# A change to a kernel

A Trainium2 kernel in raw Bass. Each change is traced through the code before it is run; then its result is given, and at the end why.

## The inputs

From the reference program:

~~~python
kernel_name = 'mk_pixart_seq_d1_seqx_r2_222b25'
~~~

The reference program's inputs, by name, type and shape:

~~~text
x: float32 [16, 256, 512]
cond_1024: float32 [16, 512]
ctx_1024: float32 [16, 256, 512]
L0_xcond_ln1_w: float32 [1024, 512]
L0_xcond_ln1_b: float32 [1024]
L0_xcond_ln2_w: float32 [1024, 512]
L0_xcond_ln2_b: float32 [1024]
L0_xcond_ln3_w: float32 [1024, 512]
L0_xcond_ln3_b: float32 [1024]
L0_xcond_qkv_w: float32 [1536, 512]
L0_xcond_sa_out_w: float32 [512, 512]
L0_xcond_q_w: float32 [512, 512]
L0_xcond_k_w: float32 [512, 512]
L0_xcond_v_w: float32 [512, 512]
L0_xcond_ca_out_w: float32 [512, 512]
L0_xcond_ffn_w1: float32 [2048, 512]
L0_xcond_ffn_b1: float32 [2048]
L0_xcond_ffn_w2: float32 [512, 2048]
L0_xcond_ffn_b2: float32 [512]
~~~

## The kernel

This version passes the check below. Parts that the changes do not touch are left out, as marked.

~~~python
from contextlib import ExitStack
import concourse.bass as bass
import numpy as np
from concourse import mybir
F32 = mybir.dt.float32
F32R = mybir.dt.float32r
ACT = mybir.ActivationFunctionType
ALU = mybir.AluOpType
AX = mybir.AxisListType
P = 128
EPS = 1e-5
ROPE_BASE = 10000.0
# ... lines 13 to 19 stand in the diff
BY_ACT = 2
NE = 3
def stage_order(B):
    N = 2 * B
    places = {}
    def put(place, *step):
        places.setdefault(place, []).append(step)
    def weight_rows(place, rows, gap, lead):
        for n, row in enumerate(rows):
            put(place + gap * n - lead, "w_load", *row)
            put(place + gap * n, "w_high", *row)
            put(place + gap * n + LOW, "w_low", *row)
    def layer_rows(layer, m):
        return [(layer, m, c) for c in range(KC)]
    def spread(first, count, units):
        last = {}
        for n, unit in enumerate(units):
            place = first + n * count // len(units)
            put(place, *unit)
            last[unit[:4]] = place
        return last
    def project(m, i, t):
        return [("project", m, i, t, c) for c in range(KC)]
    def turns(last):
        for step, place in last.items():
            put(place + 5, "rope_high", *step[1:])
            put(place + 7, "rope_low", *step[1:])
            put(place + 7, "spill", *step[1:])
    def shares(*stretches):
        last = {}
        for first, count, units in stretches:
            last.update(spread(first, count, units))
        return last
    for i in range(-1, N):
# ... lines 54 to 60 left out
        if ahead < N + 2:
# ... lines 62 to 66 left out
            for half in range(2):
                put(x_place + 3 * half, "turn_x", ahead, half)
                put(x_place + 2 + 3 * half, "x_high", ahead, half)
                put(x_place + 4 + 3 * half, "x_low", ahead, half)
        if ahead < N:
            if ahead >= B:
                put(p - 10, "ctx_load", ahead)
# ... lines 74 to 80 stand in the diff
                turns(shares((p + 46, 12, q[:4]), (p + 74, 10, q[4:])))
                shares((p + 96, 12, v[:4]), (p + 110, 14, v[4:]))
# ... lines 83 to 123 stand in the diff
            put(place + n, kind, G)
    rows = {m: layer_rows(0, m) for m in MATS}
    for c, row in enumerate(rows["o"]):
# ... lines 127 to 133 stand in the diff
            yield ("x_load", 0)
    for row in rows["k"]:
        yield ("w_load", *row)
    for row in rows["q"]:
# ... lines 138 to 143 left out
    def split(m, cs, after=None):
# ... lines 145 to 150 left out
        for kind in ("rope_high", "rope_low", "spill"):
# ... lines 152 to 158 left out
    for half in range(2):
        yield ("turn_x", 0, half)
    for half in range(2):
# ... lines 162 to 168 left out
    early = [step for place in sorted(places) if place < -24 for step in places.pop(place)]
    turns_of_x = ("turn_x", "x_high", "x_low")
    yield from project("k", 0, 0)
    yield from (step for step in early if step[0] in ("stats", "norm"))
    yield from project("q", 0, 0)
    yield from (step for step in early if step[0] == "scale")
# ... lines 175 to 185 stand in the diff
    for place in sorted(place for place in places if place < 0):
        yield from places.pop(place)
    for t in range(T):
        yield from project("v", 0, t)
    HEADS = 16 * N
    for n in range(HEADS + LAG + 6):
# ... lines 192 to 203 left out
    yield ("store", N - 1)
def block_kernel(nc, x, condT, ctxT, lnT, lnb, attnT, w1T, b1, w2T, b2, cos, sin, pick, ident_in, x1, x2, out):
    B, L, D = x.shape
    H = 2 * pick.shape[1]
    HD = D // H
    HALF = HD // 2
    F = b1.shape[1] * P
    HG = H // 2
# ... lines 212 to 218 stand in the diff
    nth = {}
    for step in order:
        kinds[step[0]] = kinds.get(step[0], 0) + 1
        nth[step] = kinds[step[0]]
    products, raw_turn = {}, {}
    for step in order:
        if step[0] == "project" and step[4] == KC - 1:
            products[step[1:4]] = len(products) + 1
# ... lines 227 to 231 left out
    for m, i, t in products:
# ... lines 233 to 235 left out
            sums[i, t] = len(sums) + 1
    NW = 4
# ... lines 238 to 244 stand in the diff
        else:
            continue
        slot_loads[slot] += 1
        raw_turn[step] = (slot, slot_loads[slot])
    raw_before, held = {}, {}
    for step in order:
        if step in raw_turn:
            slot = raw_turn[step][0]
# ... lines 253 to 255 left out
    for step in order:
# ... lines 257 to 261 left out
    NB = 3
    score_users = [step for step in order if step[0] in ("scores", "weigh", "max_turn", "mix")]
    score_turn = {step: n for n, step in enumerate(score_users)}
    NS = 5
    with ExitStack() as whole:
        turned = {m: nc.dram_tensor(f"{m}_turned", (2, D, 2, L), F32, kind="Internal").ap() for m in "qk"}
        def sem(name):
            return whole.enter_context(nc.semaphore(name))
        def keep(name, shape, dt=F32):
            return whole.enter_context(nc.sbuf_tensor(name, shape, dt))
        ident = keep("ident", [P, P])
# ... lines 273 to 289 left out
        w_split = sem("w_split")
        with ExitStack() as stage:
            def sb(name, shape, dt=F32):
                return stage.enter_context(nc.sbuf_tensor(name, shape, dt))
            w_raw = sb("w_raw", [P, NW, D])
# ... lines 295 to 301 stand in the diff
            mv = sb("mv", [P, T, 2])
            rstd_in = sb("rstd_in", [P, T])
            rstd = sb("rstd", [P, T])
            xT = sb("xT", [P, KC, L])
            (x_hi, ctx_hi), (x_lo, ctx_lo) = ([both[:, n, :, :] for n in range(2)] for both in (xx_hi, xx_lo))
            rope_c = [sb(f"rope_c{n}", [P, 2, L]) for n in range(2)]
# ... lines 308 to 323 stand in the diff
            o_lo = sb("o_lo", [P, KC, L], F32R)
            def psum(name, n):
                return stage.enter_context(nc.psum_tensor(name, [P, n, 512], F32))
            ps_s = psum("ps_s", NS)
            ps_g = psum("ps_g", NB)
            prob_row = prob.rearrange("p n t l -> p (n t l)")
            first_mods = [[prob_row[:, (KC * h + c) * D:(KC * h + c + 1) * D] for c in range(KC)] for h in range(2)]
            first_in = [[sem(f"first_mod_in{h}{part}") for part in range(2)] for h in range(2)]
# ... lines 332 to 342 stand in the diff
                                 "max_turned", "weigh_done", "mix_done", "rows_used"))
            mod_copied = sem("mod_copied")
            w_hi_done, x_full, x_hi_done, ctx_hi_done, rot_hi_done, v_done, maxes_copied, exp_done, total_done, log_done, o_hi_done = (
                sem(n) for n in ("w_hi_done", "x_full", "x_hi_done", "ctx_hi_done", "rot_hi_done", "v_done",
                                 "maxes_copied", "exp_done", "total_done", "log_done", "o_hi_done"))
# ... lines 348 to 360 stand in the diff
                return w[:, row, :].rearrange("p (s h d) -> p h s d", s=2, d=HALF)
            def bank(step):
                return bank_turn[step] % NB
# ... lines 364 to 382 left out
            def score_bank(step):
                return score_turn[step] % NS
# ... lines 385 to 400 left out
            def raw_row(layer, m, c):
                if (layer, m) == (0, "q"):
                    return first_q[c], first_q_in[c], 16
                slot, loads = raw_turn["w_load", layer, m, c]
# ... lines 405 to 424 left out
            def attention_tensor(eng):
                for step in order:
# ... lines 427 to 437 left out
                    elif kind == "mod":
# ... lines 439 to 442 left out
                        for c in range(KC):
                            if n:
                                slot, loads = raw_turn["mod_load", n, h, c]
# ... lines 446 to 450 left out
                            ins = eng.matmul(ps_g[c * 2 * B:(c + 1) * 2 * B, bank(step), :], cond_sb[:, c * B:(c + 2) * B], row,
                                             start=True, stop=True)
                        ins.then_inc(mod_done, 1)
                    elif kind == "mod_turn":
# ... lines 455 to 458 left out
                        for k in range(KC):
                            ins = eng.transpose(ps_g[:, bank(step), k * P:(k + 1) * P], mod_parts[n][:, k * P:(k + 1) * P], ident[:, :])
                        ins.then_inc(mod_turned, 1)
                    elif kind == "turn_x":
                        i, half = step[1:]
                        eng.wait_ge(x_normed, T * (i + 1))
                        for c in range(2):
                            for t in range(T):
                                k = 2 * half + c
                                ins = eng.transpose(ps_g[:, bank(step), c * L + t * P:c * L + (t + 1) * P],
                                                    xn[:, t, k * P:(k + 1) * P], ident[:, :])
                        ins.then_inc(x_turned, 1)
                    elif kind == "early":
                        row, j = 2 * step[1], step[2]
                        eng.wait_ge(w_split, nth["w_low", "ffn", row, 0])
                        for k in range(KC):
                            if k % 2 == 0:
                                eng.wait_ge(x_low_done, nth["x_low", N_ITEMS + j, k // 2])
                            for n, (w, xx) in enumerate(((w_hi, xx_hi), (w_lo, xx_hi), (w_hi, xx_lo))):
                                ins = eng.matmul(ps_g[:, bank(step), 0:L], w[:, row, k * P:(k + 1) * P], xx[:, j, k, :],
                                                 start=k == 0 and n == 0, stop=k == KC - 1 and n == 2)
                        ins.then_inc(early_done, 1)
                    elif kind == "project":
# ... lines 482 to 486 left out
                        eng.wait_ge(w_split, nth["w_low", layer, m, c])
                        hi, lo = sides(m, i)
                        for j, (a, w) in enumerate(((hi, w_hi), (hi, w_lo), (lo, w_hi))):
                            if m in "vo":
                                ins = eng.matmul(ps_g[:, b, :], a[:, c, t * P:(t + 1) * P], w[:, row, :],
                                                 start=c == 0 and j == 0, stop=c == KC - 1 and j == 2)
                                continue
                            for s in range(2):
                                ins = eng.matmul(ps_g[:, b, s * L:(s + 1) * L], w[:, row, (T * s + t) * P:(T * s + t + 1) * P], a[:, c, :],
                                                 start=c == 0 and j == 0 and s == 0, stop=c == KC - 1 and j == 2, skip_group_check=True)
# ... lines 497 to 529 stand in the diff
                        i, g = divmod(G, 2)
                        b = score_bank(step)
                        eng.wait_ge(exp_done, HG * (G + 1))
                        if g == 0:
                            eng.wait_ge(v_done, values[i, 1])
                        for c in (2 * g, 2 * g + 1):
                            cols = slice((c % 2) * L, (c % 2 + 1) * L)
                            for k in range(T):
                                for j in range(OH):
                                    n = OH * (KC * i + c) + j
                                    ins = eng.matmul(ps_s[j * HD:(j + 1) * HD, b, cols],
                                                     v_sb[i % NV][:, k, c * P + j * HD:c * P + (j + 1) * HD],
                                                     prob[:, n % NP, k, :], start=k == 0, stop=k == T - 1)
# ... lines 543 to 550 stand in the diff
                    kind = step[0]
                    if kind == "w_high":
                        layer, m, c = step[1:]
                        raw, loaded, value = raw_row(layer, m, c)
                        row = m if layer == "ffn" else MATS.index(m) * KC + c
                        eng.wait_ge(loaded, value)
                        if layer == 1:
                            used = nth["project", m, B - 1, 1, c] - products[m, B - 1, 1]
                            if c == KC - 1:
                                eng.wait_ge(product_done, products[m, B - 1, 1])
# ... lines 561 to 574 left out
                    elif kind == "turn_x":
# ... lines 576 to 584 left out
                        for c in range(2):
                            k = 2 * half + c
                            ins = eng.activation(xT[:, k, :], ps_g[:, bank(step), c * L:(c + 1) * L], ACT.Identity,
                                                 bias=gb[:, layer, KC + k, b:b + 1], scale=gb[:, layer, k, b:b + 1])
                        ins.then_inc(x_full, 1)
                    elif kind == "x_high":
                        i, half = step[1:]
                        eng.wait_ge(x_full, nth[step])
                        if i >= 2 and half == 0:
                            eng.wait_ge(product_done, x_users(i))
                        ks = slice(2 * half, 2 * half + 2)
                        eng.activation(sides("q", i)[0][:, ks, :], xT[:, ks, :], ACT.Copy).then_inc(x_hi_done, 1)
                    elif kind == "ctx_split":
                        i = step[1]
                        eng.wait_ge(ctx_in, 16 * (i - B + 1))
                        before, readers = (i - 1, "kv") if i > B else (i - 2, "qkv")
                        eng.wait_ge(product_done, max(products[m, before, t] for m in readers for t in range(T)))
# ... lines 602 to 614 stand in the diff
                        if n > NT:
# ... lines 616 to 645 stand in the diff
                        if n >= NP:
                            eng.wait_ge(mix_done, (n - NP) // OH + 1)
                        eng.activation(prob[:, n % NP, :, :].rearrange("p t l -> p (t l)"), ps_s[:, score_bank(step), :],
                                       ACT.Exp).then_inc(exp_done, 1)
                    elif kind == "o_split":
                        G = step[1]
                        i, g = divmod(G, 2)
                        eng.wait_ge(mix_done, 2 * (G + 1))
                        if i and g == 0:
                            eng.wait_ge(product_done, products["o", i - 1, 1])
                        eng.activation(o_hi[:, 2 * g:2 * g + 2, :], ps_s[:, score_bank(("mix", G)), :].rearrange("p (c l) -> p c l", l=L),
                                       ACT.Copy).then_inc(o_hi_done, 1)
                eng.preload_act_table_set("gelu_and_others")
            def attention_vector(eng):
# ... lines 660 to 662 left out
                for step in order:
# ... lines 664 to 686 left out
                    elif kind == "mod_add":
# ... lines 688 to 691 left out
                        mine = gb[:, n, h * KC:(h + 1) * KC, :]
                        of_chunk = ps_g[:, bank(("mod_turn", n, h)), :].rearrange("p (k c b) -> p k b c", c=KC, b=2 * B)
                        before = ln_b[:, n, h * KC:(h + 1) * KC].unsqueeze(2).broadcast_to([P, KC, B])
                        eng.tensor_reduce(mine, of_chunk[:, :, 0:B, :], AX.X, ALU.add).then_inc(mod_summed, 1)
                        eng.wait_ge(mod_summed, nth[step])
                        if h == 0:
                            eng.scalar_tensor_tensor(mine, mine, 1.0, before, ALU.add, ALU.add).then_inc(mod_added, 1)
                        else:
                            eng.tensor_tensor(mine, mine, before, ALU.add).then_inc(mod_added, 1)
                    elif kind == "w_low":
                        layer, m, c = step[1:]
                        raw = raw_row(layer, m, c)[0]
                        row = m if layer == "ffn" else MATS.index(m) * KC + c
# ... lines 705 to 716 stand in the diff
                        b = bank(("project", m, i, t, 0))
                        if n == 1:
                            eng.wait_ge(small_in["cos"], 16)
                            eng.wait_ge(small_in["sin"], 16)
                        eng.wait_ge(product_done, products[m, i, t])
                        if n > 2:
                            eng.wait_ge(rot_lo_done, n - 2)
                        pair = ps_g[:, b, :].rearrange("p (s l) -> p s l", s=2)
                        eng.tensor_tensor(rope_c[n % 2][:, :, :], pair, cos_sb[:, :].unsqueeze(1).broadcast_to([P, 2, L]),
                                          ALU.mult).then_inc(cos_done, 1)
                        if n > 1:
# ... lines 728 to 733 stand in the diff
                        if t == 0:
                            eng.wait_ge(res_in, 16 * (i + 1))
                        eng.tensor_tensor(res[:, t, :], ps_g[:, bank(("project", "o", i, t, 0)), :], res[:, t, :],
                                          ALU.add).then_inc(res_added, 1)
                    elif kind == "early":
                        c, j = step[1:]
                        eng.wait_ge(early_done, nth[step])
                        eng.tensor_copy(early_hidden(c)[:, j * L:(j + 1) * L], ps_g[:, bank(step), 0:L]).then_inc(early_kept, 1)
                    elif kind == "scores":
                        n = step[1]
# ... lines 744 to 765 stand in the diff
                        eng.wait_ge(o_hi_done, G + 1)
                        chunks = slice(2 * (G % 2), 2 * (G % 2) + 2)
                        eng.tensor_tensor(o_lo[:, chunks, :], ps_s[:, score_bank(("mix", G)), :].rearrange("p (c l) -> p c l", l=L),
                                          o_hi[:, chunks, :].bitcast(F32), ALU.subtract).then_inc(o_lo_done, 1)
                    elif kind == "turn_x" and step[1] >= BY_ACT:
                        i, half = step[1:]
                        layer, b = divmod(i, B)
                        if half == 0:
                            eng.wait_ge(mod_added, nth["mod_add", layer, 1])
                            if i < B or i >= N_ITEMS:
                                eng.wait_ge(x_low_done, nth["x_low", i - 1, 1])
                            else:
                                eng.wait_ge(ctx_low_done, 2 * (i - B + 1))
                        eng.wait_ge(x_turned, nth[step])
                        for c in range(2):
                            k = 2 * half + c
# ... lines 782 to 792 stand in the diff
                    kind = step[0]
                    if kind == "norm":
                        i = step[1]
                        eng.wait_ge(norm_var, i + 1)
                        if i:
                            eng.wait_ge(x_normed, T * i)
                        eng.tensor_tensor(rstd[:, :], rstd_in[:, :], neg_half[:, 0:T], ALU.pow).then_inc(rstd_done, 1)
                    elif kind == "x_low":
# ... lines 801 to 804 left out
                        eng.tensor_tensor(lo[:, ks, :], xT[:, ks, :], hi[:, ks, :].bitcast(F32), ALU.subtract).then_inc(x_low_done, 1)
# ... lines 806 to 825 left out
            def attention_sync(eng):
# ... lines 827 to 834 left out
                for step in order:
# ... lines 836 to 840 left out
                    elif kind == "mod_load":
# ... lines 842 to 848 left out
                        slot = raw_turn[step][0]
# ... lines 850 to 855 left out
                    elif kind == "w_load":
                        layer, m, c = step[1:]
                        slot = raw_turn[step][0]
                        if left := raw_left(step):
                            eng.wait_ge(*left)
                        if layer == "ffn":
                            eng.dma_start(hidden_view(m, w_raw[:, slot, :]), hidden_row(m)).then_inc(raw_in[slot], 16)
                        else:
                            eng.dma_start(w_raw[:, slot, :],
                                          attnT[layer, MATS.index(m), c * P:(c + 1) * P, :]).then_inc(raw_in[slot], 16)
                    elif kind == "ctx_load":
                        i = step[1]
                        eng.wait_ge(x_low_done, nth["x_low", i - 1, 1])
                        eng.dma_start(xT[:, :, :], ctxT[i - B].rearrange("(c p) l -> p c l", p=P)).then_inc(ctx_in, 16)
                    elif kind == "spill":
# ... lines 871 to 877 stand in the diff
                        eng.wait_ge(rot_lo_done, n)
                        eng.dma_start(out_to[1], rot_lo[:, n % NT, :, :].bitcast(F32)).then_inc(spilled[m][t], 16)
# ... lines 880 to 902 stand in the diff
                        if i:
                            eng.wait_ge(x_out, 16 * i)
                        eng.dma_start(res[:, :, :], (x1 if layer else x)[b].rearrange("(t p) d -> p t d", p=P)).then_inc(res_in, 16)
                    elif kind == "store":
                        i = step[1]
                        layer, b = divmod(i, B)
# ... lines 909 to 916 left out
        with ExitStack() as stage:
            def sb(name, shape, dt=F32):
                return stage.enter_context(nc.sbuf_tensor(name, shape, dt))
# ... lines 920 to 922 left out
            PER = U // L
            PAIRS = FC // 2
            W_PLACE = {1: 0, 2: 1, 4: 2, 5: 3, 6: 4, 7: 5, 3: 6}
            X_PLACE = {n: n - 1 for n in range(1, 8)}
# ... lines 927 to 929 left out
            X_ORDER = (1, 2, 3, 7, 5, 6, 4)
# ... lines 931 to 934 left out
            NR = 4
# ... lines 936 to 955 left out
            ps_y = stage.enter_context(nc.psum_tensor("ps_y", [P, UT, 512], F32))
            ps_h = stage.enter_context(nc.psum_tensor("ps_h", [P, 4, 512], F32))
# ... lines 958 to 1038 left out
            def bank(p, n):
                return BANK[n] if n in BANK else 3 * (p % 2)
# ... lines 1041 to 1054 left out
            def turned(u, j, half):
                return 2 * (PER * (u - 1) + j) + half + 1
            def hidden_tensor(eng):
                ahead = pairs_begun = 0
                for step in hidden:
                    if step[0] == "turn":
# ... lines 1061 to 1068 left out
                        for c in range(2):
                            for t in range(T):
                                k = 2 * half + c
                                ins = eng.transpose(ps_h[:, 2, c * L + t * P:c * L + (t + 1) * P], xn[:, t, k * P:(k + 1) * P], ident[:, :])
                        ins.then_inc(fx_turned, 1)
                    elif step[0] == "up":
# ... lines 1075 to 1082 left out
                        for j, (w, xx, k) in enumerate(products_of):
                            ins = eng.matmul(ps_h[:, c % 2, :].rearrange("p (j l) -> p j l", l=L), w[:, k * P:(k + 1) * P], xx[:, :, k, :],
# ... lines 1085 to 1429 left out
def kernel(x, cond_1024, ctx_1024, L0_xcond_ln1_w, L0_xcond_ln1_b, L0_xcond_ln2_w, L0_xcond_ln2_b,
# ... lines 1431 to 1435 left out
    B, L, D = a["x"].shape
    half = 16
    cos, sin = rope_tables(L, half)
# ... lines 1439 to 1456 left out
        "pick": np.tile(np.eye(D // (2 * half) // 2, dtype=np.float32), (2, 1)),
# ... lines 1458 to 1461 left out
    ins = [nc.dram_tensor(f"in_{n}", v.shape, mybir.dt.from_np(v.dtype), kind="ExternalInput").ap() for n, v in arrays.items()]
# ... lines 1463 to 1467 left out
~~~

## The check

Each version is built for the chip and then run in the instruction-level simulator with its race detector on. The run must end, and the outputs must be finite and agree with the reference within bounds. A version can fail by a data race, a semaphore race, a deadlock, NaN or inf, wrong values, a read of memory that it has not written, or a refusal by the build. The simulator fills memory that was never written with NaN and refuses most reads of bytes that still belong to an earlier tile.

## Change 1, to the kernel above

~~~diff
--- before.py
+++ after.py
@@ -13,7 +13,7 @@
 MATS = "qkvo"
 KC = 4
 T = 2
-LAG = 8
+LAG = 13
 WARM_START, WARM_X = 14, 14
 LOW = 5
 EARLY = 8
@@ -74,7 +74,7 @@
                 put(p + 6, "ctx_split", ahead)
             k, q, v = (project(m, ahead, 0) + project(m, ahead, 1) for m in "kqv")
             if ahead < B:
-                turns(shares((p + 29, 6, k[:4]), (p + 46, 7, k[4:])))
+                turns(spread(p + 29, 13, k))
                 spread(p + 66, 11, v)
             elif ahead == N - 1:
                 turns(shares((p + 29, 7, k[:4]), (p + 60, 12, k[4:])))
@@ -83,41 +83,37 @@
             else:
                 turns(spread(p + 18, 11, k))
                 if ahead == B:
-                    spread(p + 46, 7, v)
+                    spread(p + 51, 7, v)
                 else:
-                    shares((p + 29, 6, v[:4]), (p + 46, 7, v[4:]))
+                    spread(p + 29, 13, v)
             if ahead < N - 1:
-                turns(spread(p + 53, 13, q))
+                turns(spread(p + 42, 13, q))
         if i >= 1:
-            put(p + (14 if i == N - 1 else 20), "res_load", i - 1)
-            spread(p + 37, 9, [("project", "o", i - 1, t, c) for cs in (range(KC - 1), (KC - 1,)) for t in range(T) for c in cs])
-            put(p + 48, "store", i - 1)
+            put(p + 32, "res_load", i - 1)
+            spread(p + 55, 9, [("project", "o", i - 1, t, c) for cs in (range(KC - 1), (KC - 1,)) for t in range(T) for c in cs])
+            put(p + 66, "store", i - 1)
         if i == N - 1:
-            put(p + 52, "res_load", i)
+            put(p + 68, "res_load", i)
             for c in range(KC - 1):
-                spread(p + (58, 66, 83)[c], 6, [("project", "o", i, t, c) for t in range(T)])
+                spread(p + (73, 81, 98)[c], 6, [("project", "o", i, t, c) for t in range(T)])
         if i == N - 1:
             for j, begins in enumerate(((28, 31, 34), (49, 56, 86))):
                 for c in range(NE):
                     put(p + begins[c], "early", c, j)
         if i == B - 2:
-            weight_rows(p + 6, layer_rows(1, "k"), 3, 8)
-            weight_rows(p + 19, layer_rows(1, "q"), 3, 8)
-            weight_rows(p + 31, layer_rows(1, "v"), 3, 8)
+            weight_rows(p, layer_rows(1, "k"), 4, 7)
+            weight_rows(p + 16, layer_rows(1, "q"), 4, 7)
+            weight_rows(p + 32, layer_rows(1, "v"), 4, 7)
         if i == B:
-            weight_rows(p + 48, layer_rows(1, "o"), 3, 8)
+            weight_rows(p + 66, layer_rows(1, "o"), 4, 7)
         if i == N - 2:
-            weight_rows(p + 45, [("ffn", k, 0) for k in (0, 2, 4, 1, 3, 5, 6, 7)], 5, 15)
+            weight_rows(p + 45, [("ffn", k, 0) for k in (0, 2, 4, 1, 3, 5, 6, 7)], 5, 10)
     for G in range(2 * N):
-        for half in range(2):
-            put(24 * G + 12 * half + 12, "log", G, half)
-            put(24 * G + 12 * half + 13, "max_split", G, half)
-            put(24 * G + 12 * half + 19, "max_turn", G, half)
-            put(24 * G + 12 * half + 20, "max_copy", G, half)
-            put(24 * G + 12 * half + 23, "max_spread", G, half)
-        if G:
-            put(24 * G - 20, "stack", "k", G)
-            put(24 * G - 17, "stack", "q", G)
+        for n, kind in ((24, "log"), (25, "max_split"), (30, "max_turn"), (31, "max_copy"), (32, "max_rows")):
+            put(24 * G + n, kind, G)
+    for quad in range(2, 4 * N):
+        put(12 * quad - 20, "stack", "k", quad)
+        put(12 * quad - 17, "stack", "q", quad)
     for G in range(2 * N):
         place = 3 * (8 * G + LAG + 9) + 2
         for n, kind in enumerate(("mix", "o_split", "o_low")):
@@ -127,7 +123,7 @@
         put(4 * c + 4, "w_high", *row)
         put(4 * c + 4 + LOW, "w_low", *row)
     yield ("warm", WARM_START)
-    yield ("pick",)
+    yield ("ones",)
     for h in range(2):
         yield ("mod_load", 0, h, None)
         if h == 0:
@@ -175,11 +171,13 @@
     yield from rotated("k", 0)
     yield from project("k", 0, 1)
     yield from rotated("q", 0)
-    yield ("stack", "k", 0)
+    for quad in range(2):
+        yield ("stack", "k", quad)
     yield from (step for step in early if step[0] in turns_of_x)
     yield from project("q", 0, 1)
     yield from rotated("k", 1)
-    yield ("stack", "q", 0)
+    for quad in range(2):
+        yield ("stack", "q", quad)
     yield from split("v", range(KC), "o")
     yield from rotated("q", 1)
     yield ("b1_load",)
@@ -212,7 +210,7 @@
     FC = F // P
     ROWS = 3 * HD
     OH = 4
-    MROWS = ROWS + 2 * OH
+    MROWS = ROWS + 2
     N_ITEMS = 2 * B
     order = list(stage_order(B))
     kinds = {}
@@ -238,7 +236,7 @@
     slot_loads, turn = [0] * NW, 0
     for step in order:
         if step[0] == "w_load":
-            slot = turn % NW
+            slot = turn % (NW if turn < 3 * KC else NW - 1)
             turn += 1
         elif step[0] == "mod_load" and step[1]:
             slot = step[3]
@@ -295,7 +293,6 @@
             ln_b = sb("ln_b", [P, 3, 2 * KC])
             cond_sb = sb("cond_sb", [P, (KC + 1) * B])
             cos_sb = sb("cos_sb", [P, L])
-            pick_sb = sb("pick_sb", [P, OH])
             sin_sb = sb("sin_sb", [P, L])
             xn = sb("xn", [P, T, D])
             stats = sb("stats", [P, T, 6])
@@ -308,16 +305,17 @@
             rope_s = sb("rope_s", [P, 2, L])
             NT = 2
             rot_hi, rot_lo = (sb(f"rot_{part}", [P, NT, 2, L], F32R) for part in ("hi", "lo"))
-            NG = 3
-            qT = sb("qT", [MROWS, NG, HG, L], F32R)
-            kT = sb("kT", [MROWS, NG, HG, L], F32R)
+            NQ = 6
+            qT = sb("qT", [MROWS, NQ, OH, L], F32R)
+            kT = sb("kT", [MROWS, NQ, OH, L], F32R)
             NV = 3
             v_sb = [sb(f"v_sb{n}", [P, T, D]) if n == (N_ITEMS - 1) % NV else v_kept[(N_ITEMS - 2 - n) % NV == 0] for n in range(NV)]
             neg_max = [sb(f"neg_max{n}", [P, T, HG]) for n in range(2)]
             total = [sb(f"total{n}", [P, T, HG]) for n in range(2)]
-            log_sb = [sb(f"log_sb{n}", [P, T, OH]) for n in range(2)]
-            shift = sb("shift", [P, T, OH])
-            max_parts = sb("max_parts", [P, T, MROWS])
+            log_sb = sb("log_sb", [P, T, HG])
+            shift = sb("shift", [P, T, HG])
+            max_parts = sb("max_parts", [P, T, ROWS])
+            max_rows = [w_raw[0:2 * HG, NW - 1, n * L:(n + 1) * L] for n in range(2)]
             NP = 10
             prob = sb("prob", [P, NP, T, L])
             o_hi = sb("o_hi", [P, KC, L], F32R)
@@ -332,11 +330,12 @@
             first_q = [v_sb[1 + c // 2][:, c % 2, :] for c in range(KC)]
             first_q_in = [sem(f"first_q_in{c}") for c in range(KC)]
             mod_parts = [prob_row[:, 2 * KC * D:(2 * KC + 1) * D], w_raw[:, 0, :], w_raw[:, 0, :]]
-            small_in = {name: sem(f"{name}_in") for name in ("cond", "lnb", "ident", "pick", "cos", "sin")}
+            small_in = {name: sem(f"{name}_in") for name in ("cond", "lnb", "ident", "cos", "sin")}
             x_in, res_in, ctx_in = (sem(n) for n in ("x_in", "res_in", "ctx_in"))
             raw_in = [sem(f"raw_in{n}") for n in range(NW)]
             spilled = {m: [sem(f"spilled_{m}{t}") for t in range(T)] for m in "qk"}
-            stack_in = {m: [sem(f"stack_{m}{n}") for n in range(2)] for m in "qk"}
+            stack_in = {m: [sem(f"stack_{m}{n}") for n in range(4)] for m in "qk"}
+            max_rows_in = [sem(f"max_rows_in{n}") for n in range(2)]
             STACKS = {"q": 2, "k": 3}
             mod_done, mod_turned, x_turned, product_done, scores_done, max_turned, weigh_done, mix_done, rows_used = (
                 sem(n) for n in ("mod_done", "mod_turned", "x_turned", "product_done", "scores_done",
@@ -348,13 +347,13 @@
             parts_cleared = sem("parts_cleared")
             cond_padded = sem("cond_padded")
             early_done, early_kept = sem("early_done"), sem("early_kept")
-            constants_set, picked, mod_summed, mod_added, norm_stats, norm_means, norm_var, x_normed, x_low_done, ctx_low_done = (
-                sem(n) for n in ("constants_set", "picked", "mod_summed", "mod_added", "norm_stats", "norm_means", "norm_var",
+            constants_set, ones_set, mod_summed, mod_added, norm_stats, norm_means, norm_var, x_normed, x_low_done, ctx_low_done = (
+                sem(n) for n in ("constants_set", "ones_set", "mod_summed", "mod_added", "norm_stats", "norm_means", "norm_var",
                                  "x_normed", "x_low_done", "ctx_low_done"))
             cos_done, rope_taken, max_done, shift_done, max_hi_done, max_split, o_lo_done, res_added = (
                 sem(n) for n in ("cos_done", "rope_taken", "max_done", "shift_done", "max_hi_done",
                                  "max_split", "o_lo_done", "res_added"))
-            rstd_done, rope_added, rot_lo_done, maxes_spread = (sem(n) for n in ("rstd_done", "rope_added", "rot_lo_done", "maxes_spread"))
+            rstd_done, rope_added, rot_lo_done = (sem(n) for n in ("rstd_done", "rope_added", "rot_lo_done"))
             def by_halves(w, row, m):
                 if m not in ("q", "k"):
                     return w[:, row, :]
@@ -497,33 +496,32 @@
                         ins.then_inc(product_done if c == KC - 1 else rows_used, 1)
                     elif kind == "scores":
                         n = step[1]
-                        G, j = divmod(n, HG)
+                        quad, j = divmod(n, OH)
                         if j == 0:
                             for m in "kq":
-                                eng.wait_ge(stack_in[m][G % 2], 16 * STACKS[m] * (G // 2 + 1))
+                                eng.wait_ge(stack_in[m][quad % 4], 16 * STACKS[m] * (quad // 4 + 1))
                         for t in range(T):
-                            ins = eng.matmul(ps_s[:, score_bank(step), t * L:(t + 1) * L], qT[0:ROWS, G % NG, j, t * P:(t + 1) * P],
-                                             kT[0:ROWS, G % NG, j, :], start=True, stop=True)
+                            ins = eng.matmul(ps_s[:, score_bank(step), t * L:(t + 1) * L], qT[0:ROWS, quad % NQ, j, t * P:(t + 1) * P],
+                                             kT[0:ROWS, quad % NQ, j, :], start=True, stop=True)
                         ins.then_inc(scores_done, 1)
                     elif kind == "max_turn":
-                        G, half = step[1:]
-                        eng.wait_ge(max_split, nth[step])
-                        if G == 0:
-                            eng.wait_ge(parts_cleared, 1)
+                        G = step[1]
+                        eng.wait_ge(max_split, G + 1)
                         for t in range(T):
-                            ins = eng.transpose(ps_s[0:MROWS, score_bank(step), t * P:(t + 1) * P],
-                                                max_parts[:, t, :], ident[:, :])
+                            ins = eng.transpose(ps_s[0:2 * HG, score_bank(step), t * P:(t + 1) * P],
+                                                max_parts[:, t, 0:2 * HG], ident[:, :])
                         ins.then_inc(max_turned, 1)
                     elif kind == "weigh":
                         n = step[1]
-                        G, j = divmod(n, HG)
-                        if j % OH < 2:
-                            eng.wait_ge(maxes_spread if j % OH else maxes_copied, nth["max_turn", G, j // OH])
+                        quad, j = divmod(n, OH)
+                        if n % HG == 0:
+                            G = n // HG
+                            eng.wait_ge(max_rows_in[G % 2], 16 * 2 * (G // 2 + 1))
                         if n == 0:
-                            eng.wait_ge(picked, 2 * NG)
+                            eng.wait_ge(ones_set, 1)
                         for t in range(T):
-                            ins = eng.matmul(ps_s[:, score_bank(step), t * L:(t + 1) * L], kT[:, G % NG, j, t * P:(t + 1) * P],
-                                             qT[:, G % NG, j, :], start=True, stop=True)
+                            ins = eng.matmul(ps_s[:, score_bank(step), t * L:(t + 1) * L], kT[:, quad % NQ, j, t * P:(t + 1) * P],
+                                             qT[:, quad % NQ, j, :], start=True, stop=True)
                         ins.then_inc(weigh_done, 1)
                     elif kind == "mix":
                         G = step[1]
@@ -543,8 +541,6 @@
                             ins.then_inc(mix_done, 1)
             def attention_scalar(eng):
                 eng.preload_act_table_set("natural_log_exp_and_others")
-                for s in range(2):
-                    eng.dma_start(pick_sb[ROWS + s * OH:ROWS + (s + 1) * OH, :], pick[0:OH, 0:OH]).then_inc(small_in["pick"], 16)
                 eng.dma_start(ident[:, :], ident_in).then_inc(small_in["ident"], 16)
                 eng.dma_start(ln_b[:, :, :], lnb).then_inc(small_in["lnb"], 16)
                 for step in order:
@@ -602,13 +598,6 @@
                         for half in range(2):
                             ks = slice(2 * half, 2 * half + 2)
                             eng.activation(ctx_hi[:, ks, :], xT[:, ks, :], ACT.Copy).then_inc(ctx_hi_done, 1)
-                    elif kind == "project" and step[1] == "v" and step[4] == KC - 1:
-                        i, t = step[2:4]
-                        eng.wait_ge(product_done, products["v", i, t])
-                        if i >= NV and t == 0:
-                            eng.wait_ge(mix_done, KC * (i - NV + 1))
-                        eng.activation(v_sb[i % NV][:, t, :], ps_g[:, bank(("project", "v", i, t, 0)), :],
-                                       ACT.Copy).then_inc(v_done, 1)
                     elif kind == "rope_high":
                         n = ropes[step[1:]]
                         eng.wait_ge(rope_added, n)
@@ -616,30 +605,41 @@
                             eng.wait_ge(*rot_free(n))
                         eng.activation(rot_hi[:, n % NT, :, :], rope_c[n % 2][:, :, :], ACT.Copy).then_inc(rot_hi_done, 1)
                     elif kind == "max_copy":
-                        G, half = step[1:]
-                        step = ("max_turn", G, half)
-                        eng.wait_ge(max_turned, nth[step])
-                        if G >= NG:
-                            eng.wait_ge(weigh_done, HG * (G - NG) + OH * (half + 1))
-                        eng.activation(qT[ROWS:MROWS, G % NG, OH * half, :], ps_s[ROWS:MROWS, score_bank(step), 0:L],
+                        G = step[1]
+                        eng.wait_ge(max_turned, G + 1)
+                        if G >= 2:
+                            eng.wait_ge(max_rows_in[G % 2], 16 * 2 * (G // 2))
+                        else:
+                            eng.wait_ge(w_split, nth["w_low", 0, "o", KC - 1])
+                        eng.activation(max_rows[G % 2].bitcast(F32R), ps_s[0:2 * HG, score_bank(("max_turn", G)), 0:L],
                                        ACT.Copy).then_inc(maxes_copied, 1)
+                    elif kind == "max_rows":
+                        G = step[1]
+                        eng.wait_ge(maxes_copied, G + 1)
+                        if G >= NQ // 2:
+                            eng.wait_ge(weigh_done, HG * (G - NQ // 2 + 1))
+                        first = 2 * G % NQ
+                        for s in range(2):
+                            into = qT[ROWS + s:ROWS + s + 1, first:first + 2, :, :]
+                            eng.dma_start(into.rearrange("p g h l -> p (g h) l").bitcast(F32),
+                                          max_rows[G % 2][s * HG:(s + 1) * HG, :]).then_inc(max_rows_in[G % 2], 16)
                     elif kind == "total":
                         n = step[1]
                         G, j = divmod(n, HG)
                         eng.wait_ge(max_done, n + 1)
                         if j == 0 and G >= 2:
-                            eng.wait_ge(log_done, 2 * (G - 1))
+                            eng.wait_ge(log_done, G - 1)
                         scores = ps_s[:, score_bank(("scores", n)), :]
                         for t in range(T):
                             ins = eng.activation(scores[:, t * L:(t + 1) * L], scores[:, t * L:(t + 1) * L], ACT.Exp,
                                                  bias=neg_max[G % 2][:, t, j:j + 1], accum_out=total[G % 2][:, t, j:j + 1])
                         ins.then_inc(total_done, 1)
                     elif kind == "log":
-                        G, half = step[1:]
-                        eng.wait_ge(total_done, HG * G + OH * (half + 1))
-                        if nth[step] > 2:
-                            eng.wait_ge(shift_done, nth[step] - 2)
-                        eng.activation(log_sb[half][:, :, :], total[G % 2][:, :, OH * half:OH * (half + 1)], ACT.Ln).then_inc(log_done, 1)
+                        G = step[1]
+                        eng.wait_ge(total_done, HG * (G + 1))
+                        if G:
+                            eng.wait_ge(shift_done, G)
+                        eng.activation(log_sb[:, :, :], total[G % 2][:, :, :], ACT.Ln).then_inc(log_done, 1)
                     elif kind == "weigh":
                         n = step[1]
                         eng.wait_ge(weigh_done, n + 1)
@@ -705,12 +705,8 @@
                         eng.wait_ge(w_hi_done, nth[step])
                         eng.tensor_tensor(by_halves(w_lo, row, m), raw, by_halves(w_hi, row, m).bitcast(F32),
                                           ALU.subtract).then_inc(w_split, 1)
-                    elif kind == "pick":
-                        eng.wait_ge(small_in["pick"], 2 * 16)
-                        for r in range(NG):
-                            for half in range(2):
-                                eng.tensor_copy(kT[ROWS:MROWS, r, OH * half:OH * (half + 1), :],
-                                                pick_sb[ROWS:MROWS, :].unsqueeze(2).broadcast_to([2 * OH, OH, L])).then_inc(picked, 1)
+                    elif kind == "ones":
+                        eng.memset(kT[ROWS:MROWS, :, :, :].bitcast(F32), 1.0).then_inc(ones_set, 1)
                     elif kind == "project" and step[1] in "qk" and step[4] == KC - 1:
                         m, i, t = step[1:4]
                         n = ropes[m, i, t]
@@ -728,6 +724,12 @@
                             eng.wait_ge(rope_added, n - 1)
                         eng.tensor_tensor(rope_s[:, :, :], pair[:, ::-1, :], sin_sb[:, :].unsqueeze(1).broadcast_to([P, 2, L]),
                                           ALU.mult).then_inc(rope_taken, 1)
+                    elif kind == "project" and step[1] == "v" and step[4] == KC - 1:
+                        i, t = step[2:4]
+                        eng.wait_ge(product_done, products["v", i, t])
+                        if i >= NV and t == 0:
+                            eng.wait_ge(mix_done, KC * (i - NV + 1))
+                        eng.tensor_copy(v_sb[i % NV][:, t, :], ps_g[:, bank(("project", "v", i, t, 0)), :]).then_inc(v_done, 1)
                     elif kind == "project" and step[1] == "o" and step[4] == KC - 1:
                         i, t = step[2:4]
                         eng.wait_ge(product_done, products["o", i, t])
@@ -744,22 +746,21 @@
                         G, j = divmod(n, HG)
                         eng.wait_ge(scores_done, n + 1)
                         if j == 0 and G >= 2:
-                            eng.wait_ge(max_split, 2 * (G - 1))
+                            eng.wait_ge(max_split, G - 1)
                         eng.tensor_reduce(neg_max[G % 2][:, :, j], ps_s[:, score_bank(step), :].rearrange("p (t l) -> p t l", l=L),
                                           AX.X, ALU.max, negate=True).then_inc(max_done, 1)
                     elif kind == "max_split":
-                        G, half = step[1:]
-                        eng.wait_ge(max_done, HG * G + OH * (half + 1))
-                        if nth[step] > 1:
-                            eng.wait_ge(max_turned, nth[step] - 1)
-                        eng.wait_ge(log_done, nth[step])
-                        mine = neg_max[G % 2][:, :, OH * half:OH * (half + 1)]
-                        eng.tensor_tensor(shift[:, :, :], mine, log_sb[half][:, :, :], ALU.subtract).then_inc(shift_done, 1)
-                        eng.wait_ge(shift_done, nth[step])
-                        eng.tensor_reduce(max_parts[:, :, ROWS:ROWS + OH].bitcast(F32R), shift[:, :, :].unsqueeze(3), AX.X,
+                        G = step[1]
+                        eng.wait_ge(max_done, HG * (G + 1))
+                        if G:
+                            eng.wait_ge(max_turned, G)
+                        eng.wait_ge(log_done, G + 1)
+                        eng.tensor_tensor(shift[:, :, :], neg_max[G % 2][:, :, :], log_sb[:, :, :], ALU.subtract).then_inc(shift_done, 1)
+                        eng.wait_ge(shift_done, G + 1)
+                        eng.tensor_reduce(max_parts[:, :, 0:HG].bitcast(F32R), shift[:, :, :].unsqueeze(3), AX.X,
                                           ALU.max).then_inc(max_hi_done, 1)
-                        eng.wait_ge(max_hi_done, nth[step])
-                        eng.tensor_tensor(max_parts[:, :, ROWS + OH:MROWS], shift[:, :, :], max_parts[:, :, ROWS:ROWS + OH],
+                        eng.wait_ge(max_hi_done, G + 1)
+                        eng.tensor_tensor(max_parts[:, :, HG:2 * HG], shift[:, :, :], max_parts[:, :, 0:HG],
                                           ALU.subtract).then_inc(max_split, 1)
                     elif kind == "o_low":
                         G = step[1]
@@ -782,11 +783,6 @@
                             ins = eng.tensor_scalar(xT[:, k, :], ps_g[:, bank(step), c * L:(c + 1) * L],
                                                     gb[:, layer, k, b:b + 1], gb[:, layer, KC + k, b:b + 1], ALU.mult, ALU.add)
                         ins.then_inc(x_full, 1)
-                    elif kind == "max_spread":
-                        G, half = step[1:]
-                        eng.wait_ge(maxes_copied, nth[step])
-                        rows = qT[ROWS:MROWS, G % NG, OH * half:OH * (half + 1), :]
-                        eng.tensor_copy(rows[:, 1:OH, :], rows[:, 0:1, :].broadcast_to([2 * OH, OH - 1, L])).then_inc(maxes_spread, 1)
             def attention_gpsimd(eng):
                 eng.wait_ge(constants_set, 1)
                 for step in order:
@@ -871,7 +867,8 @@
                         m, i, t = step[1:]
                         n = ropes[m, i, t]
                         if i >= 2:
-                            eng.wait_ge(stack_in[m][t], 16 * STACKS[m] * (i - 1))
+                            for quad in (2 * t, 2 * t + 1):
+                                eng.wait_ge(stack_in[m][quad], 16 * STACKS[m] * (i - 1))
                         out_to = turned[m][i % 2, T * t * P:T * (t + 1) * P].rearrange("(p d) s l -> s p d l", d=2)
                         eng.wait_ge(rot_hi_done, n)
                         eng.dma_start(out_to[0], rot_hi[:, n % NT, :, :].bitcast(F32)).then_inc(spilled[m][t], 16)
@@ -880,23 +877,23 @@
                     elif kind == "b1_load":
                         eng.dma_start(b1_sb[:, :], b1).then_inc(b1_in, 16)
                     elif kind == "stack":
-                        m, G = step[1:]
-                        i, g = divmod(G, 2)
-                        eng.wait_ge(spilled[m][g], 32 * (i + 1))
-                        if G >= NG:
-                            eng.wait_ge(weigh_done, HG * (G - NG + 1))
-                        heads = turned[m][i % 2][g * HG * HD:(g + 1) * HG * HD]
+                        m, quad = step[1:]
+                        i, n = divmod(quad, 4)
+                        eng.wait_ge(spilled[m][n // 2], 32 * (i + 1))
+                        if quad >= NQ:
+                            eng.wait_ge(weigh_done, OH * (quad - NQ + 1))
+                        heads = turned[m][i % 2][n * OH * HD:(n + 1) * OH * HD]
                         if m == "q":
-                            eng.dma_start(qT[0:2 * HD, G % NG, :, :].bitcast(F32),
-                                          heads.rearrange("(h d) s l -> (d s) h l", d=HD)).then_inc(stack_in[m][g], 16)
-                            eng.dma_start(qT[2 * HD:ROWS, G % NG, :, :].bitcast(F32),
-                                          heads[:, 0].rearrange("(h d) l -> d h l", d=HD)).then_inc(stack_in[m][g], 16)
+                            eng.dma_start(qT[0:2 * HD, quad % NQ, :, :].bitcast(F32),
+                                          heads.rearrange("(h d) s l -> (d s) h l", d=HD)).then_inc(stack_in[m][n], 16)
+                            eng.dma_start(qT[2 * HD:ROWS, quad % NQ, :, :].bitcast(F32),
+                                          heads[:, 0].rearrange("(h d) l -> d h l", d=HD)).then_inc(stack_in[m][n], 16)
                         else:
                             for s in range(2):
-                                eng.dma_start(kT[s:2 * HD:2, G % NG, :, :].bitcast(F32),
-                                              heads[:, 0].rearrange("(h d) l -> d h l", d=HD)).then_inc(stack_in[m][g], 16)
-                            eng.dma_start(kT[2 * HD:ROWS, G % NG, :, :].bitcast(F32),
-                                          heads[:, 1].rearrange("(h d) l -> d h l", d=HD)).then_inc(stack_in[m][g], 16)
+                                eng.dma_start(kT[s:2 * HD:2, quad % NQ, :, :].bitcast(F32),
+                                              heads[:, 0].rearrange("(h d) l -> d h l", d=HD)).then_inc(stack_in[m][n], 16)
+                            eng.dma_start(kT[2 * HD:ROWS, quad % NQ, :, :].bitcast(F32),
+                                          heads[:, 1].rearrange("(h d) l -> d h l", d=HD)).then_inc(stack_in[m][n], 16)
                     elif kind == "res_load":
                         i = step[1]
                         layer, b = divmod(i, B)
~~~

### Trace

1. Diff in order:
- `LAG` 8 to 13.
- Places of k, q, v, o, res_load, store and layer-1 weights move.
- Max steps become one per G; `stack` becomes one per quad.
- `pick` becomes `ones`.
- `MROWS` becomes 98.
- From turn 12, w_loads use three `w_raw` slots.
- `pick_sb` goes; `qT`/`kT` become [98, 6, 4, L]; `log_sb`, `shift`, `max_parts` are resized; `max_rows` lies in `w_raw` slot 3.
- `stack_in` has four semaphores per matrix, and `max_rows_in` two.
- Scores, max_turn and weigh are re-indexed, and `max_turn` no longer waits `parts_cleared`.
- The copy of v moves from ScalarE to VectorE.
- `max_copy` goes to `max_rows`, and two ScalarE DMAs fill qT rows 96 and 97.
- The log, max_split, spill and stack waits are recounted.

2. Sizes. `half = 16` gives HD = 32, D = 512, H = 16, HG = 8, ROWS = 96. `mod_turn` takes 128 columns per chunk and `mod_add` views them as `c=KC, b=2 * B`, so 4·2B = 128, B = 16 and N = 32. qT stays at 6·4·256·4 = 24576 B, as 3·8·256·4 was. Space does not grow.

3. Is slot 3 still receiving weights when `max_rows` is written? `raw_row` serves layer-0 q from `first_q`, so the early w_loads are k, v, o: twelve, the last being (0, o, 3) in slot 3. `eng.wait_ge(w_split, nth["w_low", 0, "o", KC - 1])` covers it. Later turns take `turn % 3`. The slot numbers of the later `mod_load` steps stand in left-out lines.

4. max_rows counts. G=0 waits 32 on semaphore 0, G=2 waits 64. `max_copy` of G=2 waits 32 first, so increments of G=2 cannot meet the wait of G=0. Rewriting qT rows for G=3 waits weigh_done 8·1; slots 0 and 1 were last weighed as heads 0..7. Counts agree. The destination view is [1, 8, 256] and the source [8, 256]: equal element counts. The Trainium skill does not say whether the builder objects, so it stays a minor doubt.

5. The ones rows: `eng.memset(kT[ROWS:MROWS, ...], 1.0)` covers rows 96 and 97 of all six slots, and weigh n=0 waits `ones_set`. Row 96 carries the high part and row 97 the low, each multiplied by one. The arithmetic matches.

6. stack: quad 6 reuses slot 0 and waits weigh_done 4·1, the weigh of quad 0. Quad Q needs the weigh of head 4Q−21, issued in loop 4Q−21+13 = 4Q−8, before scores 4Q. No cycle there. Quad 4 shares semaphore 0 with quad 0 without a weigh wait, but on sync it follows the spill of (q, 1, 1), whose product is placed after scores 0 on TensorE. That closes it.

7. `max_turn` loses its `parts_cleared` wait. The clear itself stands in left-out lines, so whether it overlaps columns 0:16 cannot be settled here.

8. log/max_split: log G waits shift_done G before rewriting `log_sb`; max_split G waits max_turned G before rewriting `max_parts`; total waits log_done G−1 before reusing a parity. These hold.

9. The v copy on VectorE: `if i >= NV and t == 0: eng.wait_ge(mix_done, KC * (i - NV + 1))`. Is that mix always issued by TensorE without needing VectorE's later steps? Mix G has place 24G + 3·(13+9) + 2 = 24G + 68. The last mix of item i−3 is G = 2i−5, place 48i − 52.

10. Place of v. The assignment of p is left out, but the printed steps fix it. Mix of the last G=2N−1 lands at 48(N−1)+92 and that of G=2N−2 at 48(N−1)+68, and the o projections follow at p+73, p+81 and p+98, which fits p = 48·i. Stacking q for item a begins at 48a−17 and q is projected at p+42 on, so ahead = i+2: 48a−17 is p+79. Hence v's mix deadline is p+44.

11. Per branch, t=0 ends with unit 3. For ahead < B: 66 + 3·11//8 = p+70, after p+44. For ahead == B: 51 + 3·7//8 = p+53, after. For ahead == N−1: p+96 and later, after. For B < ahead < N−1: `spread(p + 29, 13, v)` gives 29 + 3·13//8 = p+33, which is before p+44. With LAG 8 the mix was at p+29, so the old p+33 stood behind it; the larger LAG turned this around.

12. Run ahead = 17 (i = 15, p = 720). VectorE reaches the copy of v at place 753 and waits mix_done ≥ 4·15 = 60. The increments reach 60 only with mix G=29, place 24·29+68 = 764 in TensorE's order. VectorE is strict FIFO, so it runs no later step meanwhile.

13. Can TensorE go from 753 to 764 without VectorE? Heads come every three places, so about three pairs of scores and weigh lie between. ps_s has NS = 5 banks, assigned by `score_turn[step] % NS`. From the first later scores: S, W, S, W, S, W, mix. The sixth user takes the bank of the first S. That bank is still wanted by `total`, which waits `max_done`, and `max_done` comes from the blocked VectorE. The exact bank-free wait is left out, but ScalarE's exp reads those scores in place, so its release must follow.

14. Is there a second closed path that needs no bank? Mix G=29 waits `exp_done` ≥ 8·30 = 240, the exp of head 239, weighed in loop 239+13 = 252 (place 756). ScalarE runs in order and meets `total` of scores issued about then; it waits max_done for heads whose reduce VectorE has not reached. Whichever of exp 239 and total 252 comes first, the bank path of step 13 still closes.

15. So VectorE waits for mix 29, TensorE for a bank released through ScalarE, and ScalarE for VectorE's reduce. Had the copy remained on ScalarE, the same early place would have blocked `total` there instead; either engine closes the loop.

16. Weighing. The cycle is in the issue order and does not depend on timing; it is met at item 17. The cleared-parts ordering and the DMA shapes are only possible doubts. Forecast: the kernel stops in a deadlock, VectorE at the v copy of the second layer's second item.

Verdict before the run: it deadlocks (chance of passing: 7 in 100).

### Result

The version failed with a data race.

~~~text
RaceCondition: Single-core race (core 0)
WRITE(w_raw) without proper synchronization with prior op READ(w_raw) that updates max_rows_in0 to 16, but this WRITE only waited on max_rows_in0 >= 0. Both are SDMA packets (numbered per (queue, engine) ring, over the whole run, in the order their producers registered them): prior is packets on HWDGE queue of Activation (qActDynamicHW) engines 0,1,2,3,4,5,6,7 (#4 on engine 0); current is packets on HWDGE queue of SP (qSPDynamicHW) engines 0,1,2,3,4,5,6,7,8,9,10,11,12,13,14,15 (#74 on engine 0): different DMA queues, and nothing but a waited semaphore orders packets across queues. Remedy: wait [cut]
Prior Instruction I-12551 : ACT DMACopy wait:S[maxes_copied]>=1 out=[dt.float32@qT_set+589824:[[6144, 1], [256, 8], [1, 256]]] in=[dt.float32@w_raw_set+1536:[[2048, 8], [1, 1], [1, 256]]] queue=qActDynamicHW mode=Copy oob_is_err=True cce_op=AluOpType.bypass single_packet=False ant_dge_precooked=False  update:S[max_rows_in0]+=16
Current Instruction I-22044 :  SP DMACopy wait:S[mod_turned]>=3 out=[dt.float32@w_raw_set+1536:[[2048, 128], [1, 512]]] in=[dt.float32@in_lnT_set+918016:[[1024, 128], [1, 512]]] queue=qSPDynamicHW mode=Copy oob_is_err=True cce_op=AluOpType.bypass single_packet=False ant_dge_precooked=True  update:S[raw_in3]+=16
~~~

## Trying a fix

The message sets the ACT copy of `max_rows` for G=0, a read at w_raw+1536, against an SP load there from in_lnT+918016. 1536 is 3·512, slot 3; 918016 is 7·131072+512, which fits mod_load (1, 1, 3). `slot = step[3]` still gives it slot 3. That load waited mod_turned 3 and no max_rows_in0. The printed remedy is cut. The `max_rows` line set this off: only w_loads left the slot. Staging needs its own memory, since shared turns would rest on unprinted mod places. It takes 2048 bytes, as one prob slot does: NP=9 still holds nine D rows of start-up data. Mix then moves one head earlier, so that exp 8G+9 does not wait ahead of it. The closed loop of steps 10 to 12 is cured by the later v place.

~~~diff
--- before.py
+++ after.py
@@ -86,5 +86,5 @@
                     spread(p + 51, 7, v)
                 else:
-                    spread(p + 29, 13, v)
+                    spread(p + 51, 7, v)
             if ahead < N - 1:
                 turns(spread(p + 42, 13, q))
@@ -116,5 +116,5 @@
         put(12 * quad - 17, "stack", "q", quad)
     for G in range(2 * N):
-        place = 3 * (8 * G + LAG + 9) + 2
+        place = 3 * (8 * G + LAG + 8) + 2
         for n, kind in enumerate(("mix", "o_split", "o_low")):
             put(place + n, kind, G)
@@ -316,7 +316,8 @@
             shift = sb("shift", [P, T, HG])
             max_parts = sb("max_parts", [P, T, ROWS])
-            max_rows = [w_raw[0:2 * HG, NW - 1, n * L:(n + 1) * L] for n in range(2)]
-            NP = 10
+            NP = 9
             prob = sb("prob", [P, NP, T, L])
+            max_stage = sb("max_stage", [2 * HG, 2, L])
+            max_rows = [max_stage[:, n, :] for n in range(2)]
             o_hi = sb("o_hi", [P, KC, L], F32R)
             o_lo = sb("o_lo", [P, KC, L], F32R)
~~~

No weight or modulation load can reach the new tensor, and the space total stays level: 2048 bytes leave prob and 2048 are added. Mix G moves to 24G+65, after the weigh of head 8G+7 and before that of 8G+9. The v copy at p+53 follows the mix it needs, at p+41. The risks are a bank order or wait in left-out lines and the lost `parts_cleared` wait of `max_turn`; a pass is somewhat less likely than another fault. Chance of passing: 46 in 100.

The patched version passed the check.

The run bears out the separate staging tensor. It does not test the two moves alone, so the loop that the try says "is cured" stays unproven: it rests on left-out bank waits, and the try guessed there. The patch cures the race, unproven on a chip. It gives up one `prob` slot and the earlier v place. `turn % (NW if turn < 3 * KC else NW - 1)` and the `w_split` wait of `max_copy` are left without a use.

## Why change 1 failed

The rule, in the message and the Trainium skill's DMA page, is that only a waited completion semaphore orders DMAs on different queues. Before the change, slot 3 held only staged weights and modulation rows, and no step parked maxes there.

A chip is exposed too: either DMA may land first. In the other direction, `max_copy` for G ≥ 2 waits only `max_turned` and `max_rows_in`, so no printed wait keeps it from overwriting a loaded modulation row before its matmul.

The trace in hindsight. Step 3 went wrong. It asked only about weights and closed with "The slot numbers of the later `mod_load` steps stand in left-out lines." They are printed: `slot = step[3]` beside `raw_turn["mod_load", n, h, c]` and `for c in range(KC)` gives slots 0 to 3. Listing every writer of slot 3 would have shown that the `w_split` wait covers the layer-0 weights alone.

Steps 13 to 16 called a deadlock certain. The order inversion is counted rightly (v at p+33, mix at p+44), but the bank release and the places of `total` were assumed. The failing run stopped at an earlier race, and the patched version moved both v and the mix, so neither run settles whether the inversion deadlocks. Step 15's aside on ScalarE is equally unproved.

To carry over. When a change parks new data in one slot of a shared staging ring, list every kind of step that takes a slot there, not only the kind whose index the change edits, and find the wait, direct or through a chain of waits, that orders each against the new reads and writes.
